# A change to a kernel

A Trainium2 kernel in raw Bass. Each change is traced through the code before it is run; then its result is given, and at the end why.

## The inputs

The reference program's inputs, by name, type and shape:

~~~text
L0_attn_x: float32 [1, 4096, 256]
L0_attn_Wv: float32 [256, 256]
L0_attn_Wk: float32 [256, 256]
L0_attn_bk: float32 [256]
L0_attn_Wq: float32 [256, 256]
L0_attn_bq: float32 [256]
L0_attn_Wo: float32 [256, 256]
L0_ffn_Wg: float32 [256, 8]
L0_ffn_W1: float32 [8, 256, 512]
L0_ffn_b1: float32 [8, 512]
L0_ffn_W2: float32 [8, 512, 256]
L0_ffn_b2: float32 [8, 256]
L0_c: float32 [1, 256]
L0_wmod: float32 [256, 1536]
L1_attn_wq: float32 [256, 256]
L1_attn_wk: float32 [256, 256]
L1_attn_wv: float32 [256, 256]
L1_attn_wo: float32 [256, 256]
L1_attn_bo: float32 [256]
L1_ffn_n1_w: float32 [256]
L1_ffn_n2_w: float32 [256]
L1_ffn_wq: float32 [256, 256]
L1_ffn_wk: float32 [256, 256]
L1_ffn_wv: float32 [256, 256]
L1_ffn_wo: float32 [256, 256]
L1_ffn_qn_w: float32 [16]
L1_ffn_kn_w: float32 [16]
L1_ffn_gate_w: float32 [4, 256]
L1_ffn_e0_up: float32 [512, 256]
L1_ffn_e0_down: float32 [256, 512]
L1_ffn_e1_w1: float32 [512, 256]
L1_ffn_e1_w2: float32 [512, 256]
L1_ffn_e1_down: float32 [256, 512]
L1_ffn_e2_l1: float32 [512, 256]
L1_ffn_e2_l2: float32 [512, 512]
L1_ffn_e2_l3: float32 [512, 512]
L1_ffn_e2_l4: float32 [256, 512]
L1_ffn_e3_down: float32 [256, 256]
L1_ffn_e3_up: float32 [512, 256]
L1_ffn_e3_out: float32 [256, 512]
L1_c: float32 [1, 256]
L1_wmod: float32 [256, 1536]
~~~

## The kernel

This version passes the check below. Parts that the changes do not touch are left out, as marked.

~~~python
from contextlib import ExitStack
import numpy as np
import concourse.bass as bass
from concourse import mybir
ALU = mybir.AluOpType
ACT = mybir.ActivationFunctionType
F32 = mybir.dt.float32
BF16 = mybir.dt.bfloat16
F32R = mybir.dt.float32r
U32 = mybir.dt.uint32
AX = mybir.AxisListType.X
P = 128
T = 4096
D = 256
KH = D // P
TILES = 4
CH = TILES * P
NC = T // CH
DECAY = 0.99
PRIMED = 1
E0, H0 = 8, 512
E1, H1 = 4, 512
HEADS, HD = 16, 16
GROUPS, GH = 4, 4
# ... lines 25 to 27 left out
BMAX = T // BROWS
BLOCKS = 2 * T // BROWS + E0 - 1
STRIDE = BMAX * BROWS
ZROWS, ZDMAS = 17, 16
SLOTS = P * ZROWS * ZDMAS
W1ROW = KH * H0 + H0 // P
W2ROW = H0 // P * D + D
UPS = ("e2_l1", "e0_up", "e2_l2", "e3_down", "e2_l3", "e3_up", "e1_w1", "e1_w2")
DOWNS = ("e0_down", "e1_down", "e2_l4", "e3_out")
WIDE = dict(zip(UPS, (H1, H1, H1, D, H1, H1, H1, H1)))
SIZE = dict(zip(UPS, (KH * H1, KH * H1, H1 // P * H1, KH * D, H1 // P * H1, KH * H1, KH * H1, KH * H1)))
START = {n: sum(SIZE[m] for m in UPS[:i]) for i, n in enumerate(UPS)}
# ... lines 40 to 56 left out
def wait_first(eng, sem, value, met=None):
    held = eng.alloc_register()
    eng.reg_mov(held, value)
    eng.wait_ge(met or sem, 1)
    eng.wait_ge(sem, held)
# ... lines 62 to 157 stand in the diff
        return handles[-1]
    return sem
# ... lines 160 to 162 left out
def fronts(nc, d, s):
    STEPS = NC + 4
    RING = 8
    XR = 4
    handles = []
    with ExitStack() as ctx:
        sb = lambda n, sh, dt=F32: ctx.enter_context(nc.sbuf_tensor("l0_" + n, sh, dt))
        sem = sem_maker(nc, "l0_", handles)
        bank = [ctx.enter_context(nc.psum_tensor(f"l0_ps{i}", [P, 512], F32)) for i in range(8)]
        wkq = sb("wkq", [P, 2, KH, D])
        bkq = sb("bkq", [P, 2, KH])
        wg = sb("wg", [P, KH, E0])
        maskT = sb("maskT", [P, P])
        dcol = sb("dcol", [P, 2])
# ... lines 177 to 196 stand in the diff
        idx = sb("idx", [P, TILES, 8], U32)
        idf = sb("idf", [P, TILES, 8])
        eq = sb("eq", [P, 2, 2, TILES, E0])
        place = sb("place", [P, TILES, E0])
# ... lines 201 to 210 left out
        (loaded, const_set, zero_set, bn_done, stats_ready, rsum_ready, rstd_ready, xh_ready,
# ... lines 212 to 215 left out
         pos_ready, zero_stored, w2_scaled, w2_stored, tab_seq) = (sem(x) for x in
            ("loaded", "const_set", "zero_set", "bn_done", "stats_ready", "rsum_ready", "rstd_ready", "xh_ready",
             "bn2_done", "stats2_ready", "rsum2_ready", "rstd2_ready", "xh2_ready",
             "trans_done", "hT_act", "hT_dve", "proj_done", "sig_done", "v_done", "vk_ready", "vt_ready", "ktrans_done", "ktok_ready", "score_done", "aT_ready",
# ... lines 220 to 229 stand in the diff
        with nc.Block() as block:
# ... lines 231 to 247 stand in the diff
                    if e + 2 < E0:
                        sp.wait_ge(w2_stored, 16 * e + 16)
                        sp.dma_start(w2[:, e % 2], d["w2"][:, e + 2]).then_inc(w2_loaded[e % 2], 16)
                sp.wait_ge(w2_stored, 16 * E0)
# ... lines 252 to 257 stand in the diff
                g.wait_ge(const_set, 2)
# ... lines 259 to 266 left out
                for step in range(STEPS):
                    a, b, q = step, step - 1, step - 4
                    if live(q):
                        g.wait_ge(pos_ready, q + 1)
                        if q == 0:
                            g.wait_ge(zero_stored, 16 * ZDMAS)
                        for t in range(TILES):
# ... lines 274 to 293 stand in the diff
                    if live(a):
                        pe.wait_ge(xh_ready, a + 1)
                        if b >= 0:
                            pe.wait_ge(h2T_dve, max(b - 1, 0))
                            pe.wait_ge(x1_ready, 2 * b)
                        for h in range(KH):
                            for t in range(TILES):
                                last = nc.tensor.transpose(bank[h][:, t * P:(t + 1) * P], xh1[:, t, h * P:(h + 1) * P], s["ident"][:])
                            last.then_inc(trans_done, 1)
                    if live(b):
                        pe.wait_ge(sig_done, 4 * b + 4)
                        pe.wait_ge(x1_ready, 2 * b)
# ... lines 306 to 310 left out
                        pe.wait_ge(state_ready, 4 * b)
                        for p in range(2):
                            for t in (2 * p, 2 * p + 1):
                                for h in range(KH):
                                    last = nc.tensor.transpose(bank[3 + p][:, (t % 2) * D + h * P:(t % 2) * D + (h + 1) * P],
                                                               kqT[:, b % 2, 0, h, t * P:(t + 1) * P], s["ident"][:])
                            last.then_inc(ktrans_done, 1)
# ... lines 318 to 323 stand in the diff
                            pe.wait_ge(h2T_act, max(a - 2, 0))
# ... lines 325 to 334 left out
                    if live(b):
# ... lines 336 to 339 left out
                        for t in range(TILES):
                            for h in range(KH):
# ... lines 342 to 347 stand in the diff
                            for t in (2 * p, 2 * p + 1):
                                for k in range(KH):
                                    last = nc.tensor.matmul(bank[5 + p][:, (t % 2) * D:(t % 2 + 1) * D], hT[:, k, t * P:(t + 1) * P],
                                                            s["wv0"][:, k, :], start=k == 0, stop=k == KH - 1)
                            last.then_inc(v_done, 1)
                    if live(c):
                        pe.wait_ge(xh2_ready, c + 1)
                        if live(a):
                            pe.wait_ge(sig_done, 4 * a + 4)
                        for h in range(KH):
                            for t in range(TILES):
                                last = nc.tensor.transpose(bank[(7, 0)[h]][:, t * P:(t + 1) * P], xh2[:, c % XR, t, h * P:(h + 1) * P], s["ident"][:])
                            last.then_inc(trans2_done, 1)
                    if live(b):
                        pe.wait_ge(vt_ready, 2 * b + 2)
                        for t in range(TILES):
                            y = bank[1 + t // 2][:, (t % 2) * D:(t % 2 + 1) * D]
                            pe.wait_ge(state_ready, 4 * b + (2 if t < 2 else 3))
# ... lines 366 to 386 left out
                    if live(r):
# ... lines 388 to 390 left out
                        for i in range(2):
# ... lines 392 to 400 stand in the diff
                        act.wait_ge(shifted, r + 1)
                        nc.scalar.activation(pr[:], log[:], ACT.Exp).then_inc(exp_done, 1)
                    if live(a):
# ... lines 404 to 406 left out
                        nc.scalar.activation(hT[:, 0, :], bank[0][:], ACT.Identity, bias=s["modc"][:, 0:1], scale=s["modc"][:, 2:3]).then_inc(hT_act, 1)
                    if live(b):
                        if b:
                            act.wait_ge(kv_done, 4 * b)
                        for p in range(2):
                            act.wait_ge(ktrans_done, b * 2 + p + 1)
                            nc.scalar.activation(merged(ktok[:, 2 * p:2 * p + 2, :]), bank[3 + p][:], ACT.Copy).then_inc(ktok_ready, 1)
                    if live(a):
                        if a >= 2:
                            act.wait_ge(y_done, 2 * (a - 1))
                        for w in range(2):
                            for h in range(KH):
                                act.wait_ge(proj_done, 4 * a + 2 * w + h + 1)
                                nc.scalar.activation(kqT[:, a % 2, w, h, :], bank[(5, 6, 7, 0)[2 * w + h]][:], ACT.Sigmoid, bias=bkq[:, w, h:h + 1]).then_inc(sig_done, 1)
                        for p in range(2):
                            act.wait_ge(v_done, 2 * a + p + 1)
                            act.wait_ge(vk_ready, 2 * a + p + 1)
# ... lines 424 to 429 stand in the diff
            @block.vector
            def _(v):
# ... lines 432 to 443 left out
                def normalise(k, c):
                    v.wait_ge(rstd_ready if k == 0 else rstd2_ready, c + 1)
                    if k == 0 and c:
                        v.wait_ge(trans_done, 2 * c)
                    if k == 1 and c >= XR:
                        v.wait_ge(scattered[c % 2], 16 * 2 * TILES * ((c - XR) // 2 + 1))
                    for t in range(TILES):
                        to = xh1[:, t, :] if k == 0 else xh2[:, c % XR, t, :]
                        last = nc.vector.tensor_scalar(to, X[:, c, t, :], mv[k][:, t, 0:1], rstd[k][:, t:t + 1], ALU.subtract, ALU.mult)
                    last.then_inc(xh_ready if k == 0 else xh2_ready, 1)
# ... lines 454 to 484 left out
                def carry_over(q):
                    v.wait_ge(rank_done, q + 1)
                    for t in range(TILES):
                        i = q * TILES + t
                        v.wait_ge(carried, i + 1)
                        nc.vector.tensor_tensor(carry[:, i + 1, :], carry[:, i, :], bank[7][:, 32 + t * E0:32 + (t + 1) * E0], ALU.add).then_inc(carried, 1)
# ... lines 491 to 493 left out
                def positions(q):
                    v.wait_ge(rank_read, q + 1)
                    for i in range(2):
                        last = nc.vector.tensor_tensor(mine[:, i], eq[:, q % 2, i], place[:], ALU.mult)
                    last.then_inc(mine_ready, 1)
                    v.wait_ge(mine_ready, q + 1)
                    nc.vector.tensor_reduce(posf[:], mine[:], AX, ALU.add).then_inc(posf_ready, 1)
                    v.wait_ge(posf_ready, q + 1)
                    nc.vector.tensor_copy(s["pos"][:, q].rearrange("p t r -> p r t"), posf[:]).then_inc(pos_ready, 1)
                def largest(c):
                    v.wait_ge(log_done, c + 1)
                    lg = bank[6][:, 0:TILES * E0].rearrange("p (t e) -> p t e", e=E0)
                    nc.vector.tensor_reduce(mx[:], lg, AX, ALU.max).then_inc(max_ready, 1)
                    v.wait_ge(max_ready, c + 1)
# ... lines 508 to 533 stand in the diff
                        v.wait_ge(score_done, b + 1)
                        if b:
# ... lines 536 to 543 stand in the diff
                        weigh(r)
                    if live(a + 1):
                        normalise(0, a + 1)
                    if live(a + 2):
                        v.wait_ge(x_loaded[a + 2], 16)
                        stats_of(0, a + 2)
                    if live(b):
                        for t in range(TILES):
                            i = b * TILES + t
                            v.wait_ge(kv_done, i + 1)
                            if i:
# ... lines 555 to 560 stand in the diff
                            nc.vector.tensor_scalar(merged(vk[:, a % 2, 2 * p:2 * p + 2, :]), bank[5 + p][:], dcol[:, 1:2], None, ALU.mult).then_inc(vk_ready, 1)
                    if live(c) and live(b):
                        turn2(c)
                    if live(b):
                        for p in range(2):
                            v.wait_ge(y_done, b * 2 + p + 1)
                            nc.vector.scalar_tensor_tensor(merged(X[:, b, 2 * p:2 * p + 2, :]), bank[1 + p][:], dcol[:, 0:1],
                                                           merged(X[:, b, 2 * p:2 * p + 2, :]), ALU.mult, ALU.add).then_inc(x1_ready, 1)
                        v.wait_ge(x1_ready, b * 2 + 2)
# ... lines 570 to 583 left out
                done(nc.vector.tensor_tensor(blk[:, 1], blk[:, 0], need[:].unsqueeze(2).to_broadcast([1, E0, BLOCKS]), ALU.mult))
                done(nc.vector.tensor_reduce(tab[:], blk[:].rearrange("p i e b -> p i b e"), AX, ALU.add))
                done(nc.vector.scalar_tensor_tensor(tab[:, 1], tab[:, 1], -1.0, bio[:], ALU.mult, ALU.add))
# ... lines 587 to 592 stand in the diff
    BT = BROWS // P
    handles = []
    with ExitStack() as ctx:
        sb = lambda n, sh, dt=F32: ctx.enter_context(nc.sbuf_tensor("ex_" + n, sh, dt))
        sem = sem_maker(nc, "ex_", handles)
# ... lines 598 to 600 left out
        WR = 5
        w1 = sb("w1", [P, WR, W1ROW])
        w2 = sb("w2", [P, WR, W2ROW])
# ... lines 604 to 607 left out
        turned, xT_ready, up_done, hid_act, hid_dve, down_done, y_ready = (sem(x) for x in
            ("turned", "xT_ready", "up_done", "hid_act", "hid_dve", "down_done", "y_ready"))
        w1_loaded, w2_loaded, x_loaded = ([sem(f"{n}{i}") for i in range(WR)] for n in ("w1_loaded", "w2_loaded", "x_loaded"))
        y_stored = [sem(f"y_stored{i}") for i in range(2)]
        with nc.Block() as block:
            @block.sync
            def _(sp):
                xs = d["xs"].rearrange("(b t p) n -> b p t n", t=BT, p=P)
                ys = d["xs"].rearrange("(b t p) n -> b p t n", t=BT, p=P)
                w1_d = d["w1"].rearrange("p e n -> e p n")
                w2_d = d["w2s"].rearrange("p e n -> e p n")
                for n in range(BLOCKS + WR):
                    i, k, m = n % WR, n // WR + 1, n - WR
                    if m >= 0:
                        to = sp.value_load(s["table"][0:1, 1, m:m + 1], min_val=0, max_val=E0 * BMAX + E0 - 2)
                        sp.wait_ge(y_ready, m + 1)
                        sp.dma_start(ys[to], y[:, m % 2]).then_inc(y_stored[m % 2], 16)
                    if n < BLOCKS:
                        e = sp.value_load(s["table"][0:1, 0, n:n + 1], min_val=0, max_val=E0 - 1)
                        at = sp.value_load(s["table"][0:1, 1, n:n + 1], min_val=0, max_val=E0 * BMAX + E0 - 2)
                        if m >= 0:
                            sp.wait_ge(turned, m + 1)
                            sp.wait_ge(hid_act, 2 * m + 2)
                            sp.wait_ge(hid_dve, 2 * m + 2)
                            sp.wait_ge(down_done, m + 1)
                        sp.dma_start(xt[:, i], xs[at]).then_inc(x_loaded[i], 16)
                        sp.dma_start(w1[:, i], w1_d[e]).then_inc(w1_loaded[i], 16)
                        sp.dma_start(w2[:, i], w2_d[e]).then_inc(w2_loaded[i], 16)
                for i in range(2):
                    sp.wait_ge(y_stored[i], 16 * ((BLOCKS + 1 - i) // 2))
            @block.tensor
            def _(pe):
# ... lines 640 to 645 left out
                            last = nc.tensor.transpose(ps_x[n % 2][:, k, t * P:(t + 1) * P], xt[:, n % WR, t, k * P:(k + 1) * P], s["ident"][:])
# ... lines 647 to 680 left out
            def _(act):
                for n in range(BLOCKS):
                    act.wait_ge(turned, n + 1)
                    if n >= 2:
                        act.wait_ge(up_done, 2 * (n - 1))
                    for k in range(KH):
                        nc.scalar.activation(xT[:, n % 2, k, :], ps_x[n % 2][:, k, :], ACT.Identity, bias=s["modc"][:, 4 + k:5 + k],
                                             scale=s["modc"][:, 6 + k:7 + k]).then_inc(xT_ready, 1)
                    if n >= 2:
                        act.wait_ge(down_done, n - 1)
                    act.wait_ge(up_done, 2 * n + 1)
                    for j in range(2):
                        nc.scalar.activation(hid[:, n % 2, j, :], ps_u[2 * (n % 2)][:, j, :], ACT.Relu,
                                             bias=w1[:, n % WR, KH * H0 + j:KH * H0 + j + 1]).then_inc(hid_act, 1)
            @block.vector
            def _(v):
                for n in range(BLOCKS + 1):
                    if n < BLOCKS:
                        if n >= 2:
                            v.wait_ge(down_done, n - 1)
                        v.wait_ge(up_done, 2 * n + 2)
                        for j in range(2, HT):
                            nc.vector.tensor_scalar(hid[:, n % 2, j, :], ps_u[2 * (n % 2) + 1][:, j - 2, :],
                                                    w1[:, n % WR, KH * H0 + j:KH * H0 + j + 1], 0.0, ALU.add, ALU.max).then_inc(hid_dve, 1)
                    if n:
                        m = n - 1
                        v.wait_ge(down_done, m + 1)
                        if m >= 2:
                            v.wait_ge(y_stored[m % 2], 16 * (m // 2))
                        nc.vector.tensor_tensor(y[:, m % 2], ps_d[m % 2][:], w2[:, m % WR, HT * D:].unsqueeze(1).to_broadcast([P, BT, D]),
                                                ALU.add).then_inc(y_ready, 1)
# ... lines 712 to 726 left out
        last = nc.vector.max(b["top"][:, t, :], b["probs"][:, t, :])
# ... lines 728 to 740 left out
        last = nc.vector.tensor_tensor(b["eq"][:, r], b["iota"][:, 0:experts].unsqueeze(1).to_broadcast([P, tiles, experts]),
                                       wide(b["idf"][:, :, r]), ALU.is_equal)
# ... lines 743 to 745 left out
        last = nc.vector.tensor_tensor(b["eq"][:, r], b["eq"][:, r], wide(b["cw"][:, :, r]), ALU.mult)
# ... lines 747 to 749 left out
def lin_keys(nc, d, s):
# ... lines 751 to 753 left out
    with ExitStack() as ctx:
        sb = lambda n, sh, dt=F32: ctx.enter_context(nc.sbuf_tensor("lk_" + n, sh, dt))
        sem = sem_maker(nc, "lk_", handles)
        bank = [ctx.enter_context(nc.psum_tensor(f"lk_ps{i}", [P, 512], F32)) for i in range(8)]
# ... lines 758 to 778 left out
        X = s["xres"]
        live = lambda c: 0 <= c < NC
        with nc.Block() as block:
            @block.sync
            def _(sp):
                for dst, src in ((wkv, d["wkv1"]), (wq, d["wq1"]), (same_head, d["same_head"])):
                    sp.dma_start(dst[:], src).then_inc(loaded, 16)
            @block.gpsimd
            def _(g):
                def gather(c, tiles=range(TILES)):
                    if c >= YR:
                        g.wait_ge(x2_ready, c - YR + 1)
                    for t in tiles:
                        for r in range(2):
                            g.indirect_dma_start(yg[:, c % YR, t, r, :], None, d["xs"],
                                                 bass.IndirectOffsetOnAxis(s["pos"][:, c, t, r:r + 1], 0)).then_inc(gathered[c % YR] if c else first_gathered[t], 16)
                def rstd_of(c):
                    g.wait_ge(stats_ready, c + 1)
                    nc.gpsimd.tensor_scalar(rstd[:], mv[:, :, 1], 1e-5, None, ALU.add).then_inc(rsum_ready, 1)
                    g.wait_ge(rsum_ready, c + 1)
                    nc.gpsimd.tensor_tensor(rstd[:], rstd[:], halfneg[:], ALU.pow).then_inc(rstd_ready, 1)
                gather(0)
                g.memset(halfneg[:], -0.5).then_inc(const_set, 1)
                g.wait_ge(const_set, 1)
                g.memset(zero[:], 0.0).then_inc(const_set, 1)
                g.wait_ge(const_set, 2)
                g.memset(vt[:], 1.0).then_inc(const_set, 1)
                gather(1, (0, 1))
                rstd_of(0)
                gather(1, (2, 3))
                for step in range(STEPS):
                    if live(step + 2):
                        gather(step + 2)
                    if live(step + 1):
                        rstd_of(step + 1)
            @block.tensor
            def _(pe):
# ... lines 816 to 828 left out
                                last = nc.tensor.transpose(bank[h][:, t * P:(t + 1) * P], xh[:, t, h * P:(h + 1) * P], s["ident"][:])
# ... lines 830 to 852 left out
            def _(act):
                act.wait_ge(const_set, 3)
                for c in range(NC):
                    act.wait_ge(trans_done, c * 2 + 1)
                    if c:
                        act.wait_ge(kv_proj, 4 * c)
                    nc.scalar.activation(hT[:, 0, :], bank[0][:], ACT.Identity, bias=s["modc"][:, 8:9], scale=s["modc"][:, 10:11]).then_inc(hT_act, 1)
                    for h in range(KH):
                        act.wait_ge(q_proj, 2 * c + h + 1)
                        if c:
                            act.wait_ge(qf_ready, 2 * (c - 1) + h + 1)
                        nc.scalar.activation(qneg[:, h, :], bank[h][:], ACT.Relu, scale=-1.0).then_inc(qneg_ready, 1)
                        act.wait_ge(qneg_ready, 2 * c + h + 1)
                        nc.scalar.activation(qneg[:, h, :], qneg[:, h, :], ACT.Exp, scale=-1.0).then_inc(qexp_ready, 1)
                    for t in range(TILES):
                        act.wait_ge(kv_proj, 4 * c + t + 1)
                        if c:
                            act.wait_ge(kf_ready, 4 * (c - 1) + t + 1)
                            act.wait_ge(sum_done, c)
                        nc.scalar.activation(kneg[:, t, :], bank[2 + t][:, 0:D], ACT.Relu, scale=-1.0).then_inc(kneg_ready, 1)
                        nc.scalar.activation(vt[:, t, :, 0:P], bank[2 + t][:, D:2 * D].rearrange("p (h n) -> p h n", h=KH), ACT.Copy).then_inc(v_ready, 1)
                        act.wait_ge(kneg_ready, 4 * c + t + 1)
                        nc.scalar.activation(kneg[:, t, :], kneg[:, t, :], ACT.Exp, scale=-1.0).then_inc(kexp_ready, 1)
            @block.vector
            def _(v):
# ... lines 878 to 920 left out
                    nc.vector.tensor_scalar(hT[:, 1, :], bank[1][:], s["modc"][:, 11:12], s["modc"][:, 9:10], ALU.mult, ALU.add).then_inc(hT_dve, 1)
# ... lines 922 to 940 left out
def project_attend_ffn(nc, d, s):
# ... lines 942 to 948 left out
    live = lambda c: 0 <= c < NC
# ... lines 950 to 958 left out
    after = first[1:] + [N]
# ... lines 960 to 998 left out
    def at(name, shape, offset, dt=F32):
        return nc.alloc_sbuf_tensor_at("pq_" + name, shape, dt, offset=offset)
    def small(name, shape, dt=F32):
        size = (int(np.prod(shape[1:])) * 4 + 31) // 32 * 32
        used["n"] += size
        return at(name, shape, smalls + used["n"] - size, dt)
    with ExitStack() as ctx:
        sem = lambda n: ctx.enter_context(nc.semaphore("pq_" + n))
# ... lines 1007 to 1012 left out
        raw = at("raw", [P, TILES, 2 * D], raw_at)
# ... lines 1014 to 1096 left out
        X = s["xres"]
# ... lines 1098 to 1115 left out
        HELD_W = HELD * PIECE
# ... lines 1117 to 1125 left out
        with nc.Block() as block:
# ... lines 1127 to 1304 left out
                        nc.gpsimd.tensor_tensor(X[:, new], X[:, new], s["bo1"][:].unsqueeze(1).to_broadcast([P, TILES, D]), ALU.add).then_inc(bo_added, 1)
# ... lines 1306 to 1350 left out
                    nc.gpsimd.tensor_tensor(X[:, c], X[:, c], s["gb1"][:].unsqueeze(1).to_broadcast([P, TILES, D]), ALU.mult).then_inc(pool_seq, 1)
# ... lines 1352 to 1382 left out
                                last = nc.tensor.transpose(ps[:, 4 + h, t * P:(t + 1) * P], xn[:, t, h * P:(h + 1) * P], s["ident"][:])
# ... lines 1384 to 1388 left out
                                last = nc.tensor.transpose(ps[:, 6 + h, t * P:(t + 1) * P], o_n[:, t, h * P:(h + 1) * P], s["ident"][:])
# ... lines 1390 to 1399 left out
                        nc.tensor.transpose(ps[:, 7, 0:P], shift[:].rearrange("p t h k -> p (t h k)"), s["ident"][:]).then_inc(st_done, 1)
# ... lines 1401 to 1403 left out
                                last = nc.tensor.matmul(ps[:, 2 + t // 2, (t % 2) * D:(t % 2 + 1) * D], oT[:, k, t * P:(t + 1) * P], s["wo1"][:, k, :],
                                                        start=k == 0, stop=k == KH - 1)
# ... lines 1406 to 1455 left out
                    nc.tensor.transpose(ps[:, 4 + c % 2, 0:P], shift[:].rearrange("p t h k -> p (t h k)"), s["ident"][:]).then_inc(st_done, 1)
# ... lines 1457 to 1545 left out
                            last = nc.tensor.transpose(tp[0][:, t * P:(t + 1) * P], f_xh[:, t, h * P:(h + 1) * P], s["ident"][:])
# ... lines 1547 to 1562 left out
                            last = nc.tensor.transpose(tp[h][:, t * P:(t + 1) * P], f_xh[:, t, h * P:(h + 1) * P], s["ident"][:])
# ... lines 1564 to 1615 left out
            def _(act):
# ... lines 1617 to 1730 left out
                for c in range(NC):
                    act.wait_ge(log_done, c + 1)
                    nc.scalar.activation(lgs[:], tp[0][:, 0:TILES * E1].rearrange("p (t e) -> p t e", e=E1), ACT.Copy).then_inc(log_copied, 1)
                    for u, (st, j) in enumerate(jobs):
                        name, _, _, _, fn, dst = st
# ... lines 1736 to 1748 left out
            def _(v):
# ... lines 1750 to 1827 left out
                        nc.vector.tensor_tensor(xh[:], xh[:], wide(s["cb1"][:]), ALU.mult).then_inc(scaled, 1)
                        v.wait_ge(scaled, new + 1)
                        v.wait_ge(x3_stored, new * 16 + 16)
                        nc.vector.tensor_tensor(X[:, new], xh[:], wide(s["sb1"][:]), ALU.add).then_inc(h4_ready, 1)
# ... lines 1832 to 2033 left out
def rows(a, k):
    return np.ascontiguousarray(a.reshape(k, P, -1).transpose(1, 0, 2))
def layout(i):
# ... lines 2037 to 2049 left out
    w2 = np.stack([rows(w, H0 // P) for w in f["L0_ffn_W2"]], axis=1).reshape(P, E0, H0 // P * D)
# ... lines 2051 to 2076 left out
def program(nc, shapes, out, upto=99):
# ... lines 2078 to 2088 left out
    d["den"] = nc.dram_tensor("den", [HEADS, T], F32, kind="Internal").ap()
# ... lines 2090 to 2095 left out
    with ExitStack() as base:
# ... lines 2097 to 2106 left out
        moe = ExitStack()
        keep(moe, "pos", [P, NC, TILES, 2], U32)
        keep(moe, "cw", [P, NC, TILES, 2])
# ... lines 2110 to 2116 stand in the diff
                experts_pass(nc, d, s)
        lin = ExitStack()
# ... lines 2119 to 2139 left out
~~~

## The check

Each version is built for the chip and then run in the instruction-level simulator with its race detector on. The run must end, and the outputs must be finite and agree with the reference within bounds. A version can fail by a data race, a semaphore race, a deadlock, NaN or inf, wrong values, a read of memory that it has not written, or a refusal by the build. The simulator fills memory that was never written with NaN and refuses most reads of bytes that still belong to an earlier tile.

## Change 1, to the kernel above

~~~diff
--- before.py
+++ after.py
@@ -62,96 +62,6 @@
     eng.free_register(held)
 def merged(ap):
     return ap.rearrange("p a b -> p (a b)")
-def setup(nc, d, s):
-    with ExitStack() as ctx:
-        sb = lambda n, sh, dt=F32: ctx.enter_context(nc.sbuf_tensor(n, sh, dt))
-        sem = lambda n: ctx.enter_context(nc.semaphore(n))
-        psum = [ctx.enter_context(nc.psum_tensor(f"set_ps{i}", [P, 512], F32)) for i in range(8)]
-        wmod = sb("wmod", [P, 2, KH, 6 * D])
-        cvec = sb("cvec", [P, 2, KH])
-        silu_c = sb("silu_c", [P, 2, KH])
-        silu_rep = sb("silu_rep", [P, 2, KH, P])
-        wvT = sb("wvT", [P, KH, D])
-        wo0 = sb("wo0", [P, KH, D])
-        raw = sb("gate_raw", [P, 4, D])
-        sign = sb("gate_sign", [P, 4, D])
-        size = sb("gate_size", [P, 4, D])
-        loaded, silu_done, rep_done, mod_done, cols_done = (sem(x) for x in
-            ("mod_loaded", "silu_done", "rep_done", "mod_done", "cols_done"))
-        raw_done, sign_done, gates_done, wv_done, fold_done = (sem(x) for x in
-            ("raw_done", "sign_done", "gates_done", "wv_done", "fold_done"))
-        with nc.Block() as block:
-            @block.sync
-            def _(sp):
-                for dst, src in ((cvec, d["cvec"]), (wmod, d["wmod"]), (wvT, d["wvT"]), (wo0, d["wo0"]),
-                                 (s["wo1"], d["wo1"]), (s["bo1"], d["bo1"])):
-                    sp.dma_start(dst[:], src).then_inc(loaded, 16)
-            @block.scalar
-            def _(act):
-                act.wait_ge(loaded, 96)
-                nc.scalar.activation(silu_c[:], cvec[:], ACT.Silu).then_inc(silu_done, 1)
-            @block.tensor
-            def _(pe):
-                pe.wait_ge(rep_done, 1)
-                for layer in range(2):
-                    for n in range(3):
-                        for k in range(KH):
-                            last = nc.tensor.matmul(psum[3 * layer + n][:], silu_rep[:, layer, k, :],
-                                                    wmod[:, layer, k, n * 512:(n + 1) * 512],
-                                                    start=k == 0, stop=k == KH - 1)
-                last.then_inc(mod_done, 1)
-                for layer in range(2):
-                    for i, m in enumerate((0, 1, 3, 4)):
-                        for h in range(KH):
-                            col = (layer * 4 + i) * KH + h
-                            for k in range(KH):
-                                last = nc.tensor.matmul(
-                                    psum[6][:, col:col + 1],
-                                    wmod[:, layer, k, m * D + h * P:m * D + (h + 1) * P],
-                                    silu_c[:, layer, k:k + 1], start=k == 0, stop=k == KH - 1)
-                last.then_inc(mod_done, 1)
-                for h in range(KH):
-                    for k in range(KH):
-                        last = nc.tensor.matmul(psum[7][:, h * D:(h + 1) * D], wvT[:, k, h * P:(h + 1) * P],
-                                                wo0[:, k, :], start=k == 0, stop=k == KH - 1)
-                last.then_inc(wv_done, 1)
-            @block.vector
-            def _(v):
-                v.wait_ge(silu_done, 1)
-                nc.vector.tensor_copy(silu_rep[:].rearrange("p a b c -> p (a b) c"),
-                                      merged(silu_c[:]).unsqueeze(2).to_broadcast([P, 2 * KH, P])).then_inc(rep_done, 1)
-                v.wait_ge(mod_done, 1)
-                nc.vector.tensor_copy(raw[:, 0, :], psum[1][:, 0:D])
-                nc.vector.tensor_copy(raw[:, 1, :], psum[2][:, D:2 * D])
-                nc.vector.tensor_copy(raw[:, 2, :], psum[4][:, 0:D])
-                nc.vector.tensor_copy(raw[:, 3, :], psum[5][:, D:2 * D])
-                nc.vector.tensor_copy(s["sb1"][:], psum[4][:, D:2 * D])
-                nc.vector.tensor_scalar(s["cb1"][:], psum[5][:, 0:D], 1.0, None, ALU.add).then_inc(raw_done, 1)
-                v.wait_ge(raw_done, 1)
-                nc.vector.tensor_scalar(sign[:], raw[:], 0.0, 2.0, ALU.is_ge, ALU.mult)
-                nc.vector.tensor_scalar(size[:], raw[:], -1.0, None, ALU.mult).then_inc(sign_done, 1)
-                v.wait_ge(sign_done, 1)
-                nc.vector.tensor_tensor(size[:], size[:], raw[:], ALU.max).then_inc(sign_done, 1)
-                v.wait_ge(sign_done, 2)
-                nc.vector.tensor_scalar(size[:], size[:], 0.25, None, ALU.max).then_inc(sign_done, 1)
-                v.wait_ge(sign_done, 3)
-                nc.vector.scalar_tensor_tensor(s["gates"][:].rearrange("p a b -> p (a b)"), merged(sign[:]), -1.0,
-                                               merged(size[:]), ALU.add, ALU.mult).then_inc(gates_done, 1)
-                v.wait_ge(mod_done, 2)
-                nc.vector.tensor_copy(s["modc"][:], psum[6][:, 0:16]).then_inc(cols_done, 1)
-                v.wait_ge(cols_done, 1)
-                for i in (1, 3, 5, 7):
-                    nc.vector.tensor_scalar(s["modc"][:, KH * i:KH * i + KH], s["modc"][:, KH * i:KH * i + KH], 1.0, None, ALU.add)
-                v.wait_ge(gates_done, 1)
-                v.wait_ge(wv_done, 1)
-                for h in range(KH):
-                    nc.vector.scalar_tensor_tensor(s["wv0"][:, h, :], psum[7][:, h * D:(h + 1) * D], 1.0 - DECAY,
-                                                   s["gates"][:, 0, :], ALU.mult, ALU.mult)
-                for k in range(KH):
-                    nc.vector.tensor_tensor(s["wo1"][:, k, :], s["wo1"][:, k, :], s["gates"][:, 2, :], ALU.mult)
-                nc.vector.tensor_tensor(s["bo1"][:], s["bo1"][:], s["gates"][:, 2, :], ALU.mult)
-                nc.vector.tensor_copy(s["gb1"][:], s["gates"][:, 3, :]).then_inc(fold_done, 1)
-                v.wait_ge(fold_done, 1)
 def sem_maker(nc, prefix, handles):
     def sem(name):
         handles.append(nc.alloc_semaphore(prefix + name))
@@ -177,20 +87,29 @@
         iota = sb("iota", [P, E0])
         before = sb("before", [P, 2, P])
         halfneg = sb("halfneg", [P, TILES])
-        zeros = sb("zeros", [P, ZROWS * D])
+        wmod = sb("wmod", [P, KH, 6 * D])
+        cvec = sb("cvec", [P, 2, KH])
+        silu_c = sb("silu_c", [P, 2, KH])
+        silu_rep = sb("silu_rep", [P, KH, P])
+        wvT = sb("wvT", [P, KH, D])
+        wo0 = sb("wo0", [P, KH, D])
+        gate_raw, gate_sign, gate_size = (sb(n, [P, 2 * D]) for n in ("gate_raw", "gate_sign", "gate_size"))
         w2 = sb("w2", [P, 2, W2ROW])
         stats, mv, rstd = ([sb(f"{n}{k}", sh) for k in range(2)] for n, sh in
                            (("stats", [P, TILES, 6]), ("mv", [P, TILES, 2]), ("rstd", [P, TILES])))
+        xh2 = sb("xh2", [P, XR, TILES, D])
+        h2T = sb("h2T", [P, KH, CH])
+        reused = nc.sbuf_base
+        zeros = sb("zeros", [P, ZROWS * D])
         xh1 = sb("xh1", [P, TILES, D])
-        xh2 = sb("xh2", [P, XR, TILES, D])
         hT = sb("hT", [P, KH, CH])
-        h2T = sb("h2T", [P, KH, CH])
         kqT = sb("kqT", [P, 2, 2, KH, CH])
         vt = sb("vt", [P, 2, TILES, D])
         vk = sb("vk", [P, 2, TILES, D])
         ktok = sb("ktok", [P, TILES, D])
         aT = sb("aT", [P, TILES, P])
         state = sb("state", [P, RING, KH * D])
+        reused_end = nc.sbuf_base
         log, pr, mask = (sb(n, [P, TILES, E0]) for n in ("log", "pr", "mask"))
         mx, z, z2 = (sb(n, [P, TILES]) for n in ("mx", "z", "z2"))
         top = sb("top", [P, TILES, 8])
@@ -220,10 +139,14 @@
              "kv_done", "state_ready", "y_done", "x1_ready", "trans2_done", "h2T_act", "h2T_dve", "log_done", "max_ready", "shifted", "exp_done", "sum_ready", "recip_ready",
              "probs_ready", "top_ready", "pair_ready", "pair_eps", "weight_ready", "eq_ready", "mask_ready", "rank_done", "carried", "rank_read", "mine_ready", "posf_ready",
              "pos_ready", "zero_stored", "w2_scaled", "w2_stored", "tab_seq"))
+        (c_loaded, ab_loaded, gate_loaded, de_loaded, v_loaded, fold_loaded, one_loaded, silu_done, rep_done, cols_done, cols_kept, cols_ready,
+         rows_done, raw_ready, signed, sized, gates_ready, wv_done, wv_ready, one_rows, one_kept, one_ready) = (sem(x) for x in
+            ("c_loaded", "ab_loaded", "gate_loaded", "de_loaded", "v_loaded", "fold_loaded", "one_loaded", "silu_done", "rep_done", "cols_done", "cols_kept",
+             "cols_ready", "rows_done", "raw_ready", "signed", "sized", "gates_ready", "wv_done", "wv_ready", "one_rows", "one_kept", "one_ready"))
         x_loaded = [sem(f"x_loaded{c}") for c in range(NC)]
         w2_loaded, scattered = ([sem(f"{n}{i}") for i in range(2)] for n in ("w2_loaded", "scattered"))
         X = s["xres"]
-        small = ((wkq, d["wkq"]), (bkq, d["bkq"]), (s["ident"], d["ident"]), (maskT, d["maskT"]), (dcol, d["dcol"]),
+        small = ((wkq, d["wkq"]), (bkq, d["bkq"]), (maskT, d["maskT"]), (dcol, d["dcol"]),
                  (wg, d["wg0"]), (iota, d["iota"]), (before, d["before"]), (bio, d["bio"]), (iow, d["iow"]))
         live = lambda c: 0 <= c < NC
         experts = lambda ap: ap.unsqueeze(2).to_broadcast([P, TILES, E0])
@@ -231,17 +154,27 @@
             @block.sync
             def _(sp):
                 x_dram = d["x"].rearrange("(c t p) n -> p c t n", t=TILES, p=P)
+                sp.dma_start(cvec[:], d["cvec"]).then_inc(c_loaded, 16)
+                sp.dma_start(wmod[:, :, 0:2 * D], d["wmod"][:, 0, :, 0:2 * D]).then_inc(ab_loaded, 16)
                 sp.dma_start(X[:, 0], x_dram[:, 0]).then_inc(x_loaded[0], 16)
+                sp.dma_start(s["ident"][:], d["ident"]).then_inc(loaded, 16)
+                for m in (2, 5):
+                    sp.dma_start(wmod[:, :, m * D:(m + 1) * D], d["wmod"][:, 0, :, m * D:(m + 1) * D]).then_inc(gate_loaded, 16)
+                sp.dma_start(wvT[:], d["wvT"]).then_inc(v_loaded, 16)
+                sp.dma_start(wo0[:], d["wo0"]).then_inc(v_loaded, 16)
                 for dst, src in small:
                     sp.dma_start(dst[:], src).then_inc(loaded, 16)
-                for c in range(1, NC):
+                sp.dma_start(X[:, 1], x_dram[:, 1]).then_inc(x_loaded[1], 16)
+                sp.dma_start(wmod[:, :, 3 * D:5 * D], d["wmod"][:, 0, :, 3 * D:5 * D]).then_inc(de_loaded, 16)
+                for c in range(2, NC):
                     sp.dma_start(X[:, c], x_dram[:, c]).then_inc(x_loaded[c], 16)
                 for e in range(2):
                     sp.dma_start(w2[:, e], d["w2"][:, e]).then_inc(w2_loaded[e], 16)
-                sp.wait_ge(zero_set, 1)
-                rows = d["xs"].rearrange("(i p r) n -> i p (r n)", p=P, r=ZROWS)
-                for i in range(ZDMAS):
-                    sp.dma_start(rows[i], zeros[:]).then_inc(zero_stored, 16)
+                sp.dma_start(s["wo1"][:], d["wo1"]).then_inc(fold_loaded, 16)
+                sp.dma_start(s["bo1"][:], d["bo1"]).then_inc(fold_loaded, 16)
+                sp.wait_ge(cols_done, 2)
+                sp.wait_ge(rows_done, 1)
+                sp.dma_start(wmod[:], d["wmod"][:, 1]).then_inc(one_loaded, 16)
                 for e in range(E0):
                     sp.wait_ge(w2_scaled, e + 1)
                     sp.dma_start(d["w2s"][:, e], w2[:, e % 2]).then_inc(w2_stored, 16)
@@ -252,6 +185,7 @@
                 sp.wait_ge(zero_stored, 16 * ZDMAS)
             @block.gpsimd
             def _(g):
+                g.memset(zeros[:], 0.0).then_inc(zero_set, 1)
                 g.memset(halfneg[:], -0.5).then_inc(const_set, 1)
                 g.wait_ge(const_set, 1)
                 g.memset(state[:, 0, :], 0.0).then_inc(const_set, 1)
@@ -274,20 +208,45 @@
                             for r in range(2):
                                 g.indirect_dma_start(d["xs"], bass.IndirectOffsetOnAxis(s["pos"][:, q, t, r:r + 1], 0),
                                                      xh2[:, q % XR, t, :], None).then_inc(scattered[q % 2], 16)
-                    e = step - 1
-                    if 0 <= e < E0:
-                        g.wait_ge(w2_loaded[e % 2], 16 * (e // 2 + 1))
-                        nc.gpsimd.tensor_tensor(w2[:, e % 2].rearrange("p (k n) -> p k n", n=D), w2[:, e % 2].rearrange("p (k n) -> p k n", n=D),
-                                                s["gates"][:, 1:2, :].to_broadcast([P, W2ROW // D, D]), ALU.mult).then_inc(w2_scaled, 1)
                     if live(a + 2):
                         rstd_of(0, a + 2)
                     if live(b):
                         rstd_of(1, b)
+                    e = step - 1
+                    if 0 <= e < E0:
+                        g.wait_ge(gates_ready, 1)
+                        g.wait_ge(w2_loaded[e % 2], 16 * (e // 2 + 1))
+                        nc.gpsimd.tensor_tensor(w2[:, e % 2].rearrange("p (k n) -> p k n", n=D), w2[:, e % 2].rearrange("p (k n) -> p k n", n=D),
+                                                s["gates"][:, 1:2, :].to_broadcast([P, W2ROW // D, D]), ALU.mult).then_inc(w2_scaled, 1)
                 for i in range(2):
                     g.wait_ge(scattered[i], 16 * TILES * NC)
             @block.tensor
             def _(pe):
-                pe.wait_ge(loaded, 16 * len(small))
+                def columns(ms, to):
+                    for i, m in enumerate(ms):
+                        for h in range(KH):
+                            for k in range(KH):
+                                last = nc.tensor.matmul(to[:, i * KH + h:i * KH + h + 1], wmod[:, k, m * D + h * P:m * D + (h + 1) * P],
+                                                        silu_c[:, layer, k:k + 1], start=k == 0, stop=k == KH - 1)
+                    last.then_inc(cols_done, 1)
+                def rows_of(m, n, to):
+                    for k in range(KH):
+                        last = nc.tensor.matmul(to, silu_rep[:, k, :], wmod[:, k, m * D:(m + n) * D], start=k == 0, stop=k == KH - 1)
+                    return last
+                layer = 0
+                pe.wait_ge(silu_done, 1)
+                pe.wait_ge(ab_loaded, 16)
+                columns((0, 1), bank[6][:, 0:4])
+                pe.wait_ge(rep_done, 1)
+                pe.wait_ge(gate_loaded, 32)
+                rows_of(2, 1, bank[3][:, 0:D])
+                rows_of(5, 1, bank[3][:, D:2 * D]).then_inc(rows_done, 1)
+                pe.wait_ge(v_loaded, 32)
+                for h in range(KH):
+                    for k in range(KH):
+                        last = nc.tensor.matmul(bank[4][:, h * D:(h + 1) * D], wvT[:, k, h * P:(h + 1) * P], wo0[:, k, :], start=k == 0, stop=k == KH - 1)
+                last.then_inc(wv_done, 1)
+                pe.wait_ge(loaded, 16 * len(small) + 16)
                 pe.wait_ge(const_set, 2)
                 for step in range(STEPS):
                     a, b, c, r = step, step - 1, step - 2, step - 3
@@ -318,6 +277,11 @@
                     if live(a):
                         pe.wait_ge(hT_act, a + 1)
                         pe.wait_ge(hT_dve, a + 1)
+                        if a == 0:
+                            pe.wait_ge(cols_kept, 1)
+                        if a == 1:
+                            pe.wait_ge(gates_ready, 1)
+                            pe.wait_ge(cols_kept, 2)
                         if a:
                             pe.wait_ge(vk_ready, 2 * a)
                             pe.wait_ge(vt_ready, 2 * a)
@@ -342,6 +306,12 @@
                                 last = nc.tensor.matmul(bank[1 + t][:, h * D:(h + 1) * D], ktok[:, t, h * P:(h + 1) * P], vk[:, b % 2, t, :],
                                                         start=True, stop=True)
                             last.then_inc(kv_done, 1)
+                    if a == 0:
+                        pe.wait_ge(cols_kept, 1)
+                        pe.wait_ge(sig_done, 4)
+                        pe.wait_ge(wv_ready, 1)
+                        pe.wait_ge(de_loaded, 16)
+                        columns((3, 4), bank[4][:, 0:4])
                     if live(a):
                         pe.wait_ge(sig_done, 4 * a + 2)
                         for p in range(2):
@@ -392,9 +362,25 @@
                             last = nc.tensor.matmul(bank[7][:, i * 32:32 + i * 32], before[:, i, :], mask[:].rearrange("p t e -> p (t e)"),
                                                     start=True, stop=True)
                         last.then_inc(rank_done, 1)
+                layer = 1
+                pe.wait_ge(one_loaded, 16)
+                pe.wait_ge(rep_done, 2)
+                pe.wait_ge(x1_ready, 2 * NC)
+                pe.wait_ge(state_ready, TILES * NC)
+                rows_of(2, 1, bank[3][:, 0:D])
+                rows_of(5, 1, bank[3][:, D:2 * D]).then_inc(rows_done, 1)
+                rows_of(3, 2, bank[4][:]).then_inc(one_rows, 1)
+                columns((0, 1), bank[2][:, 0:4])
             @block.scalar
             def _(act):
-                act.wait_ge(loaded, 16 * len(small))
+                act.wait_ge(c_loaded, 16)
+                nc.scalar.activation(silu_c[:], cvec[:], ACT.Silu).then_inc(silu_done, 1)
+                act.wait_ge(zero_set, 1)
+                rows = d["xs"].rearrange("(i p r) n -> i p (r n)", p=P, r=ZROWS)
+                for i in range(ZDMAS):
+                    act.dma_start(rows[i], zeros[:]).then_inc(zero_stored, 16)
+                act.wait_ge(loaded, 16 * len(small) + 16)
+                act.wait_ge(cols_ready, 1)
                 for step in range(STEPS):
                     a, b, c, r = step, step - 1, step - 2, step - 3
                     if live(r):
@@ -424,6 +410,8 @@
                             nc.scalar.activation(merged(vt[:, a % 2, 2 * p:2 * p + 2, :]), bank[5 + p][:], ACT.Copy).then_inc(vt_ready, 1)
                     if live(c):
                         act.wait_ge(trans2_done, 2 * c + 1)
+                        if c == 0:
+                            act.wait_ge(cols_ready, 2)
                         if c:
                             act.wait_ge(log_done, c)
                         nc.scalar.activation(h2T[:, 0, :], bank[7][:], ACT.Identity, bias=s["modc"][:, 4:5], scale=s["modc"][:, 6:7]).then_inc(h2T_act, 1)
@@ -508,26 +496,62 @@
                     nc.vector.tensor_tensor(log[:], lg, experts(mx[:]), ALU.subtract).then_inc(shifted, 1)
                 def turn2(c):
                     v.wait_ge(trans2_done, 2 * c + 2)
+                    if c == 0:
+                        v.wait_ge(cols_ready, 2)
                     if c:
                         v.wait_ge(log_done, c)
                     nc.vector.tensor_scalar(h2T[:, 1, :], bank[0][:], s["modc"][:, 7:8], s["modc"][:, 5:6], ALU.mult, ALU.add).then_inc(h2T_dve, 1)
-                v.memset(zeros[:], 0.0).then_inc(zero_set, 1)
+                def keep_columns(i, at, src):
+                    v.wait_ge(cols_done, i)
+                    nc.vector.tensor_copy(s["modc"][:, at:at + 4], src).then_inc(cols_kept, 1)
+                    v.wait_ge(cols_kept, i)
+                    nc.vector.tensor_scalar(s["modc"][:, at + 2:at + 4], s["modc"][:, at + 2:at + 4], 1.0, None, ALU.add).then_inc(cols_ready, 1)
+                def spread_silu(layer):
+                    v.wait_ge(silu_done, 1)
+                    nc.vector.tensor_copy(silu_rep[:], silu_c[:, layer, :].unsqueeze(2).to_broadcast([P, KH, P])).then_inc(rep_done, 1)
+                def keep_gates(layer):
+                    v.wait_ge(rows_done, layer + 1)
+                    nc.vector.tensor_copy(gate_raw[:], bank[3][:]).then_inc(raw_ready, 1)
+                    v.wait_ge(raw_ready, layer + 1)
+                    nc.vector.tensor_scalar(gate_sign[:], gate_raw[:], 0.0, 2.0, ALU.is_ge, ALU.mult).then_inc(signed, 1)
+                    nc.vector.tensor_scalar(gate_size[:], gate_raw[:], -1.0, None, ALU.mult).then_inc(sized, 1)
+                    v.wait_ge(sized, 3 * layer + 1)
+                    nc.vector.tensor_tensor(gate_size[:], gate_size[:], gate_raw[:], ALU.max).then_inc(sized, 1)
+                    v.wait_ge(sized, 3 * layer + 2)
+                    nc.vector.tensor_scalar(gate_size[:], gate_size[:], 0.25, None, ALU.max).then_inc(sized, 1)
+                    v.wait_ge(sized, 3 * layer + 3)
+                    v.wait_ge(signed, layer + 1)
+                    nc.vector.scalar_tensor_tensor(s["gates"][:, 2 * layer:2 * layer + 2, :].rearrange("p a b -> p (a b)"), gate_sign[:], -1.0,
+                                                   gate_size[:], ALU.add, ALU.mult).then_inc(gates_ready, 1)
+                spread_silu(0)
+                keep_columns(1, 0, bank[6][:, 0:4])
                 v.wait_ge(x_loaded[0], 16)
                 stats_of(0, 0)
                 normalise(0, 0)
+                keep_gates(0)
+                v.wait_ge(wv_done, 1)
+                v.wait_ge(gates_ready, 1)
+                for h in range(KH):
+                    last = nc.vector.scalar_tensor_tensor(s["wv0"][:, h, :], bank[4][:, h * D:(h + 1) * D], 1.0 - DECAY, s["gates"][:, 0, :],
+                                                          ALU.mult, ALU.mult)
+                last.then_inc(wv_ready, 1)
+                spread_silu(1)
                 v.wait_ge(x_loaded[1], 16)
                 stats_of(0, 1)
-                v.wait_ge(loaded, 16 * len(small))
+                v.wait_ge(loaded, 16 * len(small) + 16)
                 nc.vector.tensor_scalar(carry[:, 0, :], iota[:], float(STRIDE), None, ALU.mult).then_inc(carried, 1)
                 for step in range(STEPS):
                     a, b, c, r, q = step, step - 1, step - 2, step - 3, step - 4
                     if live(a):
                         v.wait_ge(trans_done, 2 * a + 2)
+                        if a == 0:
+                            v.wait_ge(cols_ready, 1)
                         if a:
                             v.wait_ge(v_done, 2 * a)
                         nc.vector.tensor_scalar(hT[:, 1, :], bank[1][:], s["modc"][:, 3:4], s["modc"][:, 1:2], ALU.mult, ALU.add).then_inc(hT_dve, 1)
                     if live(q):
                         carry_over(q)
+                        positions(q)
                     if live(c):
                         normalise(1, c)
                     if live(b):
@@ -536,8 +560,6 @@
                             v.wait_ge(y_done, 2 * b)
                         nc.vector.tensor_tensor(aT[:], bank[2][:].rearrange("p (t n) -> p t n", t=TILES),
                                                 maskT[:].unsqueeze(1).to_broadcast([P, TILES, P]), ALU.mult).then_inc(aT_ready, 1)
-                    if live(q):
-                        positions(q)
                     if live(c) and not live(b):
                         turn2(c)
                     if live(r):
@@ -555,6 +577,8 @@
                                 v.wait_ge(state_ready, i)
                             nc.vector.scalar_tensor_tensor(state[:, (i + 1) % RING, :], state[:, i % RING, :], DECAY ** P, bank[1 + t][:],
                                                            ALU.mult, ALU.add).then_inc(state_ready, 1)
+                    if a == 0:
+                        keep_columns(2, 4, bank[4][:, 0:4])
                     if live(a):
                         for p in range(2):
                             v.wait_ge(v_done, 2 * a + p + 1)
@@ -587,6 +611,18 @@
                 done(nc.vector.scalar_tensor_tensor(tab[:, 1], tab[:, 0], float(BMAX), tab[:, 1], ALU.mult, ALU.add))
                 done(nc.vector.tensor_scalar(tab[:, 0], tab[:, 0], float(E0 - 1), None, ALU.min))
                 done(nc.vector.tensor_copy(s["table"][:], tab[:]))
+                keep_gates(1)
+                v.wait_ge(one_rows, 1)
+                nc.vector.tensor_copy(s["sb1"][:], bank[4][:, 0:D])
+                nc.vector.tensor_scalar(s["cb1"][:], bank[4][:, D:2 * D], 1.0, None, ALU.add).then_inc(one_kept, 1)
+                keep_columns(3, 8, bank[2][:, 0:4])
+                v.wait_ge(gates_ready, 2)
+                v.wait_ge(fold_loaded, 32)
+                for k in range(KH):
+                    nc.vector.tensor_tensor(s["wo1"][:, k, :], s["wo1"][:, k, :], s["gates"][:, 2, :], ALU.mult)
+                nc.vector.tensor_tensor(s["bo1"][:], s["bo1"][:], s["gates"][:, 2, :], ALU.mult)
+                nc.vector.tensor_copy(s["gb1"][:], s["gates"][:, 3, :]).then_inc(one_ready, 1)
+                v.wait_ge(one_ready, 1)
     release(nc, handles)
 def experts_pass(nc, d, s):
     HT = H0 // P
@@ -2110,7 +2146,6 @@
         keep(moe, "table", [1, 2, BLOCKS], U32)
         with ExitStack() as layer0:
             keep(layer0, "wv0", [P, KH, D], side="right")
-            setup(nc, d, s)
             if upto > 2:
                 fronts(nc, d, s)
             if upto > 2:
~~~

### Trace

1. Hunks in order.
   - `setup` is deleted, with its block and its `loaded, 96` wait.
   - `fronts` allocates `wmod` (one layer), `cvec`, `silu_c`, `silu_rep`, `wvT`, `wo0` and the gate buffers; `xh2`, `h2T` and `zeros` move.
   - 22 semaphores are added; `ident` leaves `small`.
   - Sync: loads are reordered, and layer 1 is reloaded into `wmod`.
   - GpSimd: takes the `zeros` memset; w2 scaling moves and waits `gates_ready`.
   - PE: prologue into banks 6, 3 and 4; new waits at a == 0 and a == 1; `columns((3, 4), bank[4])` in step 0; layer 1 tail into banks 3, 4 and 2.
   - Scalar: Silu, the zero stores, `cols_ready` waits.
   - Vector: `keep_columns`, `spread_silu`, `keep_gates`, the `wv0` fold, `positions` moved, tail folds.
   - `program` drops the `setup` call.

2. Space. The additions per partition are wmod 2*1536*4 = 12288 bytes, silu_rep 1024, wvT 2048, wo0 2048, gate buffers 3*2048 = 6144 and two 16-byte columns: 23584 bytes. The full total cannot be formed, because allocations are left out. The large visible ones (state 16 KiB, kqT 16, zeros 17, xh2 16, xres 32, w2 10, wmod 12) do not approach 208 KiB. `reused` and `reused_end` only record a base and are not used in the printed lines.

3. Start-up inputs. Does PE read `silu_c` before it exists? Scalar waits `c_loaded, 16`, runs Silu and raises `silu_done`; PE has `pe.wait_ge(silu_done, 1)` and `ab_loaded, 16`. The row matmuls wait `rep_done, 1` and `gate_loaded, 32`, which is both loads in full. wvT and wo0 share `v_loaded`, and its wait of 32 is also the full count. `loaded` now totals `16 * len(small) + 16`, with ident included, and every printed waiter uses that value. No partial-count wait appears here.

4. Zero stores. GpSimd memsets `zeros` and raises `zero_set`; Scalar waits 1 and issues 16 DMAs on `zero_stored`. The scatters wait `16 * ZDMAS` at q == 0, so the rows are zeroed first. The memset bytes are not shared with `halfneg` or `state`.

5. Reload of `wmod`. Its layer 0 readers are columns (0,1), rows 2 and 5, and columns (3,4). Sync waits `cols_done, 2` and `rows_done, 1` before `d["wmod"][:, 1]`. Those PE increments come in order and cover all three groups. wvT and wo0 are separate buffers. At the tail PE waits `one_loaded, 16` before reading layer 1.

6. `silu_rep` is rewritten by `spread_silu(1)`. Its readers are the two `rows_of` calls, and Vector has already passed `v.wait_ge(rows_done, layer + 1)` with layer 0. PE's tail waits `rep_done, 2`.

7. Deadlock, by hand. Vector: spread, `keep_columns(1)` (needs cols_done 1), stats, `keep_gates(0)`, then the wv fold. PE's prologue needs only loads, silu and rep. In step 0 PE waits `cols_kept, 1`, `sig_done, 4` and `wv_ready, 1`. Scalar needs `cols_ready, 1`, already past on Vector's side. Vector's `keep_columns(2)` in step 0 waits cols_done 2, which PE raises after sig_done 4; Scalar's sigmoids do not wait on Vector's later work. Vector's `normalise(0, 1)` before it needs trans_done 2, already issued. No cycle appears.

8. Prologue banks. Bank 6 is read by `keep_columns(1, 0, bank[6][:, 0:4])`; PE's first projection into bank 6 follows `pe.wait_ge(cols_kept, 1)`. Bank 3 is copied to `gate_raw`, and the chain raw_ready, gates_ready, `wv_ready` ends in PE's step 0 wait on `wv_ready, 1`. So the step 1 writes to bank 3 are ordered. Bank 4's wv product is likewise read before `wv_ready`, and columns (3,4) follow that wait.

9. The second content of bank 4 has a reader too: `keep_columns(2, 4, bank[4][:, 0:4])` on Vector, in step 0 under `if a == 0`. What is PE's next write to bank 4, and what orders it after that copy? The guard offered is `pe.wait_ge(cols_kept, 2)` under `if a == 1`.

10. PE's step 1 (a = 1, b = 0), in code order: first `live(a)` waits `xh_ready, 2`, `h2T_dve, 0` and `x1_ready, 0`, and transposes into banks 0 and 1. Then `live(b)` waits `sig_done, 4` and `x1_ready, 0`; five lines are left out; then `state_ready, 0`. It then issues `nc.tensor.transpose(bank[3 + p]...)`: p = 1 writes all of bank 4, columns 0 to 511. Only after that comes the `live(a)` block that holds the wait on `cols_kept, 2`. The guard stands below the first write it would have to protect.

11. Could an earlier wait imply the copy? Vector's step 0 order is hT, `normalise(0, 1)` (raises xh_ready to 2), the wait on `x_loaded[2]`, `stats_of(0, 2)`, then `keep_columns(2)`, then the vk writes. So `xh_ready, 2` is raised before the copy. `sig_done, 4` comes from Scalar, whose sigmoids run before PE even issues columns (3,4). The zero-valued waits are empty. vk_ready would imply the copy, but its printed wait at a == 1 is again below the transposes. The five hidden lines are unchanged, so they cannot name `cols_kept`; whether they wait on something of Vector's is not shown, and the printed vk guard lower down suggests not.

12. Timing of that pair. Vector still has to wait for the third chunk of x and run its statistics before copying, while PE has four v groups, twelve transposes and the scores before bank 4. Unless a left-out line orders the pair, an overlap, or a full overwrite of columns 0 to 3, is realistic. The Trainium skill's PSUM page says that a TensorE write and a VectorE read in one bank and quadrant at once raise a collision, with no arbitration by the hardware.

13. Remaining places. The tail: PE waits `x1_ready, 2 * NC` and `state_ready, 32` before banks 3, 4 and 2; x1 covers the reads of banks 1 and 2, and state covers the kv reads. Folds of wo1 and bo1 wait `fold_loaded, 32`. `positions` now directly follows `carry_over`, with its wait on `rank_read` retained. Scalar and Vector wait `cols_ready, 2` before the first h2T.

14. Weighing: the order between Vector's copy out of bank 4 and PE's transposes into bank 4 in step 1 is missing on every printed path, and a race detector should report it whichever goes first. Wrong `modc` columns would only be a consequence of it. The forecast is a data race on PSUM bank 4, with some doubt left for the unseen five lines.

Verdict before the run: it fails with a data race (chance of passing: 12 in 100).

### Result

The version failed with a semaphore race.

~~~text
SemaphoreRace: Pool (I-242) increments semaphore 187:l0_scattered0 from 128 to 144 and is not ordered after DVE (I-2141)'s wait for it >= 128, which can be met by Pool (I-170) (incremented it to 16), Pool (I-173) (incremented it to 32), Pool (I-176) (incremented it to 48), Pool (I-179) (incremented it to 64), Pool (I-182) (incremented it to 80), Pool (I-185) (incremented it to 96), Pool (I-188) (incremented it to 112), Pool (I-191) (incremented it to 128) and also by Pool (I-173) (incremented it to 32), Pool (I-176) (incremented it to 48), Pool (I-179) (incremented it to 64), Pool (I-182) (incremented it to 80), Pool (I-185) (incremented it to 96), Pool (I-188) (incremented it to 112), Pool (I-191) (incremented it to 128) and this update: on hardware the wait may pass after either.
~~~

## Trying a fix

Pool I-242 raises l0_scattered0 from 128 to 144 with no order after DVE I-2141's wait for 128, so I-242 could replace I-170 in its count. At step 6, `normalise(1, c)` with c = 4 waits for 16*2*4 = 128, chunks 0 and 2 being q's of that parity up to 0 alone: chunk 0 gives 8*16 = 128. Chunk 2 makes the next increment, once `pos_ready` is 3. The change put `positions(q)`, q = 2, above `normalise(1, c)`, which frees Pool before the wait. The cure here puts `positions(q)` below that wait; directly below it keeps the intended early place. The same inversion recurs for c = 5 to 7. Separately, in case step 10's bank 4 gap is real, the wait for `cols_kept` 2 moves above the `bank[3 + p]` transposes.

~~~diff
--- before.py
+++ after.py
@@ -269,4 +269,6 @@
                         last.then_inc(score_done, 1)
                         pe.wait_ge(state_ready, 4 * b)
+                        if b == 0:
+                            pe.wait_ge(cols_kept, 2)
                         for p in range(2):
                             for t in (2 * p, 2 * p + 1):
@@ -282,5 +284,4 @@
                         if a == 1:
                             pe.wait_ge(gates_ready, 1)
-                            pe.wait_ge(cols_kept, 2)
                         if a:
                             pe.wait_ge(vk_ready, 2 * a)
@@ -552,7 +553,8 @@
                     if live(q):
                         carry_over(q)
-                        positions(q)
                     if live(c):
                         normalise(1, c)
+                    if live(q):
+                        positions(q)
                     if live(b):
                         v.wait_ge(score_done, b + 1)
~~~

Every scatter of chunk c - 2 now needs a `pos_ready` that Vector raises below its wait on `scattered`, so the increment to 144 is ordered after that wait. The moved `cols_kept` wait needs only PE's step 0 work, the third x chunk and Vector's step 0, so it closes no cycle. No space or semaphore count changes. The remaining doubt is a further race in the left-out lines or in the layer 1 tail that the first message hid. Chance of passing: 77 in 100.

The patched version passed the check.

The run confirms the order `normalise(1, c)` before `positions(q)`; the patched version was not run on a chip. That hunk cures the fault and gives up only ranking ahead of the normalise. The bank 4 hunk guesses at five left-out lines, was not tested alone, and may add needless order.

## Why change 1 failed

An increment that a wait did not count and that could replace a counted one is safe only if it is ordered after the wait or after the increments counted. The Trainium skill's DMA page gives the cause: with two DMAs in flight on one semaphore, the later one's engine completions can fill the count. Before the change, `positions(q)` stood below the wait. On a chip Vector could overwrite `xh2` slot 0 while a chunk 0 scatter still reads it (not run).

The trace in hindsight. Step 13 went wrong: "`positions` now directly follows `carry_over`, with its wait on `rank_read` retained." It checked the inputs of the moved call and not what its `pos_ready` increment releases. Following `g.wait_ge(pos_ready, q + 1)` to `.then_inc(scattered[q % 2], 16)`, then to the Vector wait on the same index in `normalise`, would have shown the fault where the kernel's `step` is 6. The shared index, `XR = 4` and the wait are all printed.

Steps 9 to 12 and 14 rested the verdict on bank 4. The order in step 10 matches the print, but step 11 guessed that the unseen lines hold no ordering wait ("suggests not"), and step 14 turned that into the forecast. The message does not name bank 4. The patched version added a wait there, so its pass does not show whether one was missing; the left-out lines may order the pair.

To carry over. When a call that raises a semaphore is moved ahead of a wait on the same engine, follow that semaphore to the instructions it releases, DMAs included. If one of them increments the semaphore being waited on, and the wait does not count that increment though it could replace a counted one, it must be ordered after the wait or after the increments that the wait counts.
